# A change to a kernel

A Trainium2 kernel in raw Bass. Each change is traced through the code before it is run; then its result is given, and at the end why.

## The inputs

From the reference program:

~~~python
kernel_name = 'mk_prb_d2_jaxref_r8_069a81'
~~~

The reference program's inputs, by name, type and shape:

~~~text
L0_attn_x: float32 [1, 2048, 128]
L0_attn_Wq: float32 [128, 128]
L0_attn_Wk: float32 [128, 128]
L0_attn_Wv: float32 [128, 128]
L0_attn_Wo: float32 [128, 128]
L0_attn_bo: float32 [128]
L0_ffn_Wqkv: float32 [6, 128, 3072]
L0_ffn_q_scale: float32 [6, 64]
L0_ffn_k_scale: float32 [6, 64]
L0_ffn_Wo: float32 [6, 1024, 128]
L0_ffn_ln_g: float32 [6, 128]
L0_ffn_ln_b: float32 [6, 128]
L0_ffn_W1: float32 [6, 128, 682]
L0_ffn_b1: float32 [6, 682]
L0_ffn_W2: float32 [6, 341, 128]
L0_ffn_b2: float32 [6, 128]
L1_attn_theta_log: float32 [64]
L1_attn_nu_log: float32 [64]
L1_attn_gamma_log: float32 [64]
L1_attn_B_re: float32 [64, 128]
L1_attn_B_im: float32 [64, 128]
L1_attn_C_re: float32 [128, 64]
L1_attn_C_im: float32 [128, 64]
L1_attn_D: float32 [128]
L1_ffn_fast_b: float32 [16, 16]
L1_ffn_w_fc: float32 [512, 128]
L1_ffn_w_proj: float32 [128, 512]
L1_ffn_u: float32 [512, 16]
L1_ffn_v: float32 [16, 128]
L1_ffn_gate: float32 []
~~~

## The kernel

This version passes the check below. Parts that the changes do not touch are left out, as marked.

~~~python
from contextlib import ExitStack
import concourse.bass as bass
import numpy as np
from concourse import mybir
F32 = mybir.dt.float32
BF16 = mybir.dt.bfloat16
F32R = mybir.dt.float32r
I32 = mybir.dt.int32
HI_BITS = -4096
ALU = mybir.AluOpType
ACT = mybir.ActivationFunctionType
AX = mybir.AxisListType
P = 128
T = 2048
D = 128
NT = T // P
NG = 4
# ... lines 18 to 22 left out
WIN = 32
INNER = HEADS * DH
FF = int(D * 4 * 2 / 3)
# ... lines 26 to 29 left out
UNITS = NT * UT
BODY = 8
WCH = 2 * INNER // BANK
LAG = 5
# ... lines 34 to 39 stand in the diff
def program(nc, a, out):
    ctx = ExitStack()
    with ctx:
        def sb(name, shape, dt=F32):
            return ctx.enter_context(nc.sbuf_tensor(name, shape, dt))
        def sem(name):
            return ctx.enter_context(nc.semaphore(name))
        PS = ctx.enter_context(nc.psum_tensor("PS", [P, 8, BANK], F32))
# ... lines 48 to 51 left out
        ident = sb("ident", [P, P])
# ... lines 53 to 55 left out
        loaded_x = sem("loaded_x")
        loaded_const = sem("loaded_const")
        const_ready = sem("const_ready")
        ident_ready = sem("ident_ready")
        a_w = sb("a_w", [P, 4 * D])
        a_bo = sb("a_bo", [P, 1])
        a_maskf = sb("a_maskf", [P, 2, 2 * P])
# ... lines 63 to 68 stand in the diff
        l_fb = sb("l_fb", [16, 16])
        l_ut = sb("l_ut", [16, 512])
        l_v = sb("l_v", [16, D])
        loaded_a = sem("loaded_a")
        loaded_l = sem("loaded_l")
        wqkv = sb("wqkv", [P, 3 * INNER])
        wo = sb("wo", [P, HEADS // 2, D])
        w1 = sb("w1", [P, 2 * FF])
        w2 = sb("w2", [P, len(FCH), D])
# ... lines 78 to 83 left out
        loaded_tab, loaded_qkv, loaded_wo, loaded_mlp = (sem(n) for n in
                                                        ("loaded_tab", "loaded_qkv", "loaded_wo", "loaded_mlp"))
        w_hi = sb("w_hi", [P, 2 * INNER], F32R)
        w_lo = sb("w_lo", [P, 2 * INNER], F32R)
        w_cut = [sb(f"w_cut{i}", [P, BANK], I32) for i in range(2)]
        w_cut_ready, w_hi_ready, w_lo_ready = (sem(n) for n in ("w_cut_ready", "w_hi_ready", "w_lo_ready"))
        w = dict(PS=PS, XT=XT, XN=XN, X0=X0, X1=X1, ident=ident, ident_bf=ident_bf, mean_w=mean_w, eps_c=eps_c,
# ... lines 91 to 97 stand in the diff
        stage_norm_input(nc, a, w)
        stage_mixed_attention(nc, a, w)
        stage_layers(nc, a, w)
        stage_last_layer(nc, a, w, out)
def stage_norm_input(nc, a, m):
    PS, XT, XN, X0, X1 = m["PS"], m["XT"], m["XN"], m["X0"], m["X1"]
    with ExitStack() as ctx:
        def sb(name, shape, dt=F32):
            return ctx.enter_context(nc.sbuf_tensor(name, shape, dt))
        def sem(name):
            return ctx.enter_context(nc.semaphore(name))
        xin = sb("xin", [P, NT, D])
        sqr = sb("sqr", [P, T])
        turned = sem("turned")
        xt_ready = sem("xt_ready")
        mean_done = sem("mean_done")
        centred = sem("centred")
        squared = sem("squared")
        var_done = sem("var_done")
        logged = sem("logged")
        rstd_ready = sem("rstd_ready")
        xn_ready = sem("xn_ready")
        x0_set = sem("x0_set")
        x0_shifted = sem("x0_shifted")
        block = ctx.enter_context(nc.Block())
        @block.sync
        def _(sp):
            sp.dma_start(m["ident"][:, :], a["c_ident"]).then_inc(m["loaded_const"], 16)
# ... lines 126 to 137 left out
            sp.dma_start(flat(m["wo"][:, :, :]), a["l_wo"][0, :, :]).then_inc(m["loaded_wo"], 16)
            sp.dma_start(m["w1"][:, :], a["L0_ffn_W1"][0, :, :]).then_inc(m["loaded_mlp"], 16)
            sp.dma_start(flat(m["w2"][:, :, :]), a["l_w2"][0, :, :]).then_inc(m["loaded_mlp"], 16)
            sp.dma_start(m["par"][:, :], a["l_par"][0, :, :]).then_inc(m["loaded_mlp"], 16)
            for t, n in ((m["l_vec"], "l_vec"), (m["l_gate"], "l_gate"), (m["l_b"], "l_b"), (m["l_ct"], "l_ct"),
                         (m["l_fb"], "L1_ffn_fast_b"), (m["l_ut"], "l_ut"), (m["l_v"], "L1_ffn_v")):
                sp.dma_start(t[:, :], a[n]).then_inc(m["loaded_l"], 16)
            sp.dma_start(m["l_w"][:, :, :], a["l_w"]).then_inc(m["loaded_l"], 16)
        @block.gpsimd
        def _(pool):
            pool.memset(m["mean_w"][:, :], 1.0 / D).then_inc(m["const_ready"], 1)
# ... lines 149 to 168 left out
        def _(act):
            for g in range(NG):
                act.wait_ge(turned, 4 * g + 4)
                act.activation(XT[:, g * GT:(g + 1) * GT], PS[:, g, :], ACT.Copy).then_inc(xt_ready, 1)
# ... lines 173 to 176 left out
            def upper_w(c):
                act.wait_ge(m["w_cut_ready"], c + 1)
                act.activation(m["w_hi"][:, c * BANK:(c + 1) * BANK], m["w_cut"][c % 2][:, :].bitcast(F32), ACT.Copy)\
                   .then_inc(m["w_hi_ready"], 1)
# ... lines 181 to 184 left out
            act.activation(sqr[:, :], flat(PS[:, 0:4, :]), ACT.Ln, bias=m["eps_c"][:, 0:1]).then_inc(logged, 1)
            act.wait_ge(logged, 1)
            for h in range(2):
                half = sqr[:, h * T // 2:(h + 1) * T // 2]
                act.activation(half, half, ACT.Exp, scale=-0.5).then_inc(rstd_ready, 1)
            upper_w(2)
            upper_w(3)
            for g in range(NG):
                act.wait_ge(xn_ready, g + 1)
                act.activation(X0[64:128, PAD + 1 + g * GT:PAD + 1 + (g + 1) * GT],
                               XN[64:128, g * GT:(g + 1) * GT], ACT.Copy).then_inc(x0_shifted, 1)
        @block.vector
        def _(dve):
            dve.wait_ge(m["loaded_const"], 16)
            dve.tensor_copy(m["ident_bf"][:, :], m["ident"][:, :]).then_inc(m["ident_ready"], 1)
            for g in range(NG):
                dve.wait_ge(mean_done, g + 1)
                dve.tensor_tensor(XN[:, g * GT:(g + 1) * GT], XT[:, g * GT:(g + 1) * GT], PS[:, 4 + g, :],
                                  ALU.subtract).then_inc(centred, 1)
            def layernorm():
                dve.wait_ge(m["const_ready"], 4)
                for g in range(NG):
                    cols = slice(g * GT, (g + 1) * GT)
                    dve.wait_ge(rstd_ready, 1 + g // 2)
                    dve.tensor_tensor(XN[:, cols], XN[:, cols], sqr[:, cols], ALU.mult).then_inc(xn_ready, 1)
# ... lines 210 to 214 left out
            for c in range(WCH):
                w = m["wqkv"][:, c * BANK:(c + 1) * BANK]
                cut = m["w_cut"][c % 2]
                if c >= 2:
                    dve.wait_ge(m["w_hi_ready"], c - 1)
                dve.tensor_scalar(cut[:, :], w.bitcast(I32), HI_BITS, None, ALU.bitwise_and)\
                   .then_inc(m["w_cut_ready"], 1)
                dve.wait_ge(m["w_cut_ready"], c + 1)
                dve.tensor_tensor(m["w_lo"][:, c * BANK:(c + 1) * BANK], w, cut[:, :].bitcast(F32), ALU.subtract)\
                   .then_inc(m["w_lo_ready"], 1)
            layernorm()
def stage_mixed_attention(nc, a, m):
    PS, XT, XN, maskf, bmask = m["PS"], m["XT"], m["XN"], m["a_maskf"], m["a_bmask"]
    LH, E = 4, 8
# ... lines 229 to 233 left out
    PB = PS[0:LW, 1, :]
    SCO = PS[:, 2:4, :].rearrange("p b n -> p (b n)").rearrange("p (h n) -> p h n", h=LH)
    PTB = PS[:, 4:6, :].rearrange("p b n -> p (b n)")
# ... lines 237 to 239 left out
    OL = PS[:, 6, 2 * P + GW:2 * P + GW + LH * (E + 1)].rearrange("p (h e) -> p h e", h=LH)
    CX = PS[0:GW, 7, 0:GW + 1]
    with ExitStack() as ctx:
        def sb(name, shape, dt=F32):
            return ctx.enter_context(nc.sbuf_tensor(name, shape, dt))
        def sem(name):
            return ctx.enter_context(nc.semaphore(name))
# ... lines 247 to 303 left out
        def _(pe):
            def slot(b, k, on_):
                if on_(0):
# ... lines 307 to 311 left out
                    for h in range(LH):
                        last = pe.matmul(PB[:, h * P:(h + 1) * P], wq_z[:, h, :], x, start=True, stop=True)
                    last.then_inc(S["pe_proj"], 1)
                if on_(2):
# ... lines 316 to 318 left out
                    for h in range(LH):
                        for c in range(2):
                            last = pe.transpose(PTB[:, (2 * h + c) * P:(2 * h + c + 1) * P],
# ... lines 322 to 334 left out
                def scores(hs):
# ... lines 336 to 340 left out
                    for h in hs:
                        for c in range(2):
                            last = pe.matmul(SCO[:, h, c * P:(c + 1) * P], qz[j % 2][:, h, :],
# ... lines 344 to 369 left out
                if on_(2):
# ... lines 371 to 373 left out
                    for h in range(LH):
                        for c in range(2):
                            last = pe.matmul(OL[:, h, :], pt[:, (2 * h + c) * P:(2 * h + c + 1) * P],
# ... lines 377 to 438 left out
        def _(dve):
            def heads(x, n=GH):
                return x.rearrange("p (h e) -> p h e", h=n)
            def slot(b, k, on_):
# ... lines 443 to 448 left out
                def context(j, i):
# ... lines 450 to 456 left out
                    dve.reciprocal(cr[:, :], cd[:, :]).then_inc(S["dve_cra"], 1)
                    dve.wait_ge(S["dve_cra"], nb)
                    dve.scalar_tensor_tensor(out=cn[(i + 1) % 2][:, :], in0=cx[:, 0:GW], scalar=cr[:, 0:1],
                                             in1=bmask[:, :], op0=ALU.mult, op1=ALU.mult).then_inc(S["dve_cn"], 1)
                if on_(1):
# ... lines 462 to 465 left out
                    dve.tensor_reduce(mx[:, :], SCO, AX.X, ALU.max).then_inc(S["dve_mx"], 1)
                    dve.wait_ge(S["dve_mx"], n)
                    dve.wait_ge(S["act_ex"], n - 1)
                    dve.tensor_tensor(sm[:, :, :], SCO, mx[:, :].unsqueeze(2).to_broadcast([P, LH, 2 * P]),
                                      ALU.subtract).then_inc(S["dve_sm"], 1)
                if on_(0):
# ... lines 472 to 474 left out
                    dve.tensor_reduce(qs[i][:, :], heads(qe[i][:, :]), AX.X, ALU.add).then_inc(S["dve_qs"], 1)
                    dve.wait_ge(S["dve_qs"], n)
                    dve.wait_ge(S["pool_qf"], n - 2)
                    dve.reciprocal(qi[i][:, :], qs[i][:, :]).then_inc(S["dve_qi"], 1)
# ... lines 479 to 481 left out
                    dve.scalar_tensor_tensor(out=kf[i][:, :], in0=ke[i][:, :], scalar=1.0, in1=kp[i][:, :],
                                             op0=ALU.min, op1=ALU.add).then_inc(S["dve_kf"], 1)
# ... lines 484 to 487 left out
                if on_(1):
# ... lines 489 to 491 left out
                    dve.tensor_copy(oc[j % 4][:, LW:D], OG).then_inc(S["dve_og"], 1)
                if on_(2):
                    j = k - 2
                    n = n_(b, j)
                    dve.reciprocal(oi[:, :], OL[:, :, E]).then_inc(S["dve_oi"], 1)
# ... lines 497 to 500 left out
                if on_(3):
                    j = k - 3
                    cols = bass.ds(b * (TB * P) + j * P, P)
                    dve.scalar_tensor_tensor(out=XT[:, cols], in0=CT, scalar=m["a_bo"][:, 0:1], in1=XT[:, cols],
                                             op0=ALU.add, op1=ALU.add).then_inc(S["dve_xt"], 1)
# ... lines 506 to 516 left out
        def _(pool):
            def heads(x):
                return x.rearrange("p (h e) -> p h e", h=GH)
            def slot(b, k, on_):
                n = n_(b, k)
                i = k % 2
                if on_(0):
                    pool.wait_ge(S["pe_proj"], n - 2)
                    pool.tensor_tensor(xs[i][:, :], XN[:, bass.ds(b * (TB * P) + k * P, P)],
                                       ones[:, 0:1].to_broadcast([P, P]), ALU.mult).then_inc(S["pool_xs"], 1)
# ... lines 527 to 550 left out
            for v in vl:
                last = pool.memset(v[:, :, :], 1.0)
            last.then_inc(zeroed, 1)
            pool.wait_ge(zeroed, 1)
            pool.wait_ge(m["loaded_a"], 64)
            for h in range(LH):
                last = pool.tensor_copy(wq_z[:, h, h * E:(h + 1) * E], m["a_w"][:, h * E:(h + 1) * E])
            last.then_inc(zeroed, 1)
            pool.wait_ge(zeroed, 2)
            tiles(pool, slot)
def stage_layers(nc, a, m):
    PS, X0, X1 = m["PS"], m["X0"], m["X1"]
# ... lines 563 to 567 left out
    w_cut_ready, w_hi_ready, w_lo_ready = m["w_cut_ready"], m["w_hi_ready"], m["w_lo_ready"]
    QK = [PS[:, 0, :], PS[:, 1, :]]
    VB = PS[:, 2, :]
    TR = PS[:, 3, :]
    PO = PS[:, 4, :]
    SO = PS[:, 5:7, :]
    SC, OC, OE = 0, 2 * 2 * WIN, DH + 1
    AC = PS[:, 7, 0:P]
# ... lines 576 to 578 left out
    with ExitStack() as ctx:
        def sb(name, shape, dt=F32):
            return ctx.enter_context(nc.sbuf_tensor(name, shape, dt))
        def sem(name):
            return ctx.enter_context(nc.semaphore(name))
# ... lines 584 to 607 left out
        on = [sb(f"on{i}", [P, 2, 2, DH]) for i in range(2)]
        xc = sb("xc", [P, T])
        sqt = sb("sqt", [P, P])
        ve = sb("ve", [P, 1])
# ... lines 612 to 617 stand in the diff
            "sq_ready", "v_ready", "qkt_ready", "po_ready", "p_ready",
            "ss_ready", "qn_ready", "cm_ready", "qr_ready", "ri_ready", "on_ready", "mx_ready", "sm_ready",
            "kp_ready", "sg_ready", "rn_ready", "rs_ready")}
        S = unit_sems
        x_cut_ready, x_hi_ready, x_lo_ready = (sem(n) for n in ("x_cut_ready", "x_hi_ready", "x_lo_ready"))
        x_staged, tab_ready, lay_ready, x1_ready = (sem(n) for n in ("x_staged", "tab_ready", "lay_ready", "x1_ready"))
        mean_done, centred, squared, var_done, var_ready, rstd_ready, spread, scaled, xn_ready = (
            sem(n) for n in ("f_mean_done", "f_centred", "f_squared", "f_var_done", "f_var_ready", "f_rstd_ready",
                             "f_spread", "f_scaled", "f_xn_ready"))
        ha_done, hg_done, gl_ready, h_ready, mo_done, x0_ready = (
            sem(n) for n in ("ha_done", "hg_done", "gl_ready", "h_ready", "mo_done", "x0_ready"))
# ... lines 629 to 639 left out
        def layer_slots(eng, slot, l, after=None):
# ... lines 641 to 654 left out
        def _(sp):
# ... lines 656 to 658 left out
            def load_wo(l):
                sp.dma_start(flat(wo[:, :, :]), a["l_wo"][bass.ds(l, 1), :, :].rearrange("o p n -> p (o n)"))\
# ... lines 661 to 676 left out
        def _(pe):
# ... lines 678 to 684 left out
            def slot(l, b, k, on_):
# ... lines 686 to 698 left out
                def values(windows):
# ... lines 700 to 702 left out
                    for w in windows:
                        for h in range(2):
                            last = pe.matmul(VB[64 * h:64 * h + 64, w * P:(w + 1) * P],
# ... lines 706 to 711 left out
                if on_(3) or on_(4):
                    pe.wait_ge(S["po_ready"], n_po(l, b, k) - 1)
                    last = None
                    if on_(3):
                        j = k - 3
                        pe.wait_ge(S["p_ready"], n_unit(l, b, j))
                        for p in range(2):
                            last = pe.transpose(PO[:, p * P:(p + 1) * P], pr[j % 2][:, p, :], m["ident"][:, :])
                    if on_(4):
                        j = k - 4
                        pe.wait_ge(S["on_ready"], n_unit(l, b, j))
                        for p in range(2):
                            last = pe.transpose(PO[:, (2 + p) * P:(3 + p) * P],
                                                on[j % 2][:, p, :, :].rearrange("p a b -> p (a b)"), m["ident"][:, :])
                    last.then_inc(S["po_done"], 1)
                if on_(5):
# ... lines 728 to 732 left out
                    for p in range(2):
                        last = pe.matmul(AC, wo[:, 2 * g + p, :], po[(k - 1) % 2][:, (2 + p) * P:(3 + p) * P],
                                         start=(g == 0 and p == 0), stop=(g == UT - 1 and p == 1))
                    last.then_inc(S["wo_done"], 1)
                if on_(2):
# ... lines 738 to 740 left out
                    for p in range(4):
                        last = pe.transpose(TR[:, p * P:(p + 1) * P], qr[j % 2][:, p * P:(p + 1) * P], m["ident"][:, :])
                    last.then_inc(S["tr_done"], 1)
# ... lines 744 to 767 left out
                if on_(3):
                    j = k - 3
                    for p in range(2):
                        for w in range(4):
                            for h in range(2):
                                rows = slice(64 * h, 64 * h + 64)
                                last = pe.matmul(SO[WIN * w:WIN * w + WIN, h, OC + p * OE:OC + (p + 1) * OE],
# ... lines 775 to 782 left out
                if on_(2):
                    j = k - 2
                    g = j % UT
                    for p in range(2):
                        for w in range(4):
                            for h in range(2):
                                rows = slice(64 * h, 64 * h + 64)
                                last = pe.matmul(SO[WIN * w:WIN * w + WIN, h, SC + p * 64:SC + (p + 1) * 64],
# ... lines 791 to 804 left out
            def outp(l, g):
# ... lines 806 to 810 left out
                for c, (o, n) in enumerate(FCH):
                    last = pe.matmul(PS[:, 6 + g % 2, :], w2[0:n, c, :], hb[g % 2][c][0:n, :],
# ... lines 813 to 864 left out
        def _(act):
# ... lines 866 to 908 left out
            def upper_w(l, c):
                act.wait_ge(w_cut_ready, l * WCH + (c + 1))
                act.wait_ge(S["qk_done"], n_unit(l, 0, -1))
                act.activation(w_hi[:, c * BANK:(c + 1) * BANK], w_cut[c % 2][:, :].bitcast(F32), ACT.Copy)\
                   .then_inc(w_hi_ready, 1)
# ... lines 914 to 943 left out
        def _(dve):
# ... lines 945 to 954 left out
            def halve_x(l, b, t):
# ... lines 956 to 962 left out
                dve.tensor_tensor(x_lo[t % 2][:, :], x, x_cut[:, :].bitcast(F32), ALU.subtract).then_inc(x_lo_ready, 1)
            def halve_w(l, c):
# ... lines 965 to 967 left out
                dve.wait_ge(w_hi_ready, n - 2)
                dve.tensor_scalar(w_cut[c % 2][:, :], w.bitcast(I32), HI_BITS, None, ALU.bitwise_and)\
                   .then_inc(w_cut_ready, 1)
                dve.wait_ge(w_cut_ready, n)
                dve.wait_ge(S["qk_done"], n_unit(l, 0, -1))
                dve.tensor_tensor(w_lo[:, c * BANK:(c + 1) * BANK], w, w_cut[c % 2][:, :].bitcast(F32), ALU.subtract)\
                   .then_inc(w_lo_ready, 1)
            def centre(mu, n, c0):
                dve.wait_ge(mean_done, n)
                static = isinstance(c0, int)
                dve.tensor_tensor(xc[:, slice(c0, c0 + P) if static else bass.ds(c0, P)],
                                  X1[:, slice(PAD + c0, PAD + c0 + P) if static else bass.ds(c0 + PAD, P)],
                                  mu, ALU.subtract).then_inc(centred, 1)
            def variance(va, n):
                dve.wait_ge(var_done, n)
                dve.wait_ge(rstd_ready, n - 1)
                dve.tensor_scalar(ve[:, :], va, LN_EPS, None, ALU.add).then_inc(var_ready, 1)
            def scale(rb, n, cols):
                dve.wait_ge(spread, n)
                dve.wait_ge(squared, n)
                dve.tensor_tensor(xc[:, cols], xc[:, cols], rb, ALU.mult).then_inc(scaled, 1)
# ... lines 989 to 993 left out
            def slot(l, b, k, on_):
                sc = SO[:, :, SC:SC + P].rearrange("p h (r e) -> p h r e", r=2)
                o = SO[:, :, OC:OC + 2 * OE].rearrange("p h (r e) -> p h r e", e=OE)
                if on_(3):
                    j = k - 3
                    dve.wait_ge(S["s_done"], n_unit(l, b, j))
                    dve.tensor_reduce(mx[j % 2][:, :, :], sc, AX.X, ALU.max).then_inc(S["mx_ready"], 1)
                if on_(4):
                    j = k - 4
                    dve.wait_ge(S["pv_done"], n_unit(l, b, j))
                    dve.reciprocal(ri[j % 2][:, :, :], o[:, :, :, DH]).then_inc(S["ri_ready"], 1)
# ... lines 1005 to 1017 left out
                if on_(4):
# ... lines 1019 to 1021 left out
                    dve.tensor_tensor(on[j % 2][:, :, :, :].rearrange("p r h e -> p h r e"), o[:, :, :, 0:DH],
                                      ri[j % 2][:, :, :].unsqueeze(3).to_broadcast([P, 2, 2, DH]), ALU.mult)\
                       .then_inc(S["on_ready"], 1)
                if on_(2):
# ... lines 1026 to 1030 left out
                    dve.tensor_tensor(qr[j % 2][:, :], cm[j % 2][:, :], rs[j % 2][:, :], ALU.add)\
                       .then_inc(S["qr_ready"], 1)
                if on_(1):
# ... lines 1034 to 1038 left out
                    dve.tensor_tensor(heads(qn[i][:, :]), heads(QK[i]),
                                      rn[i][:, :].unsqueeze(2).to_broadcast([P, 8, DH]), ALU.mult)\
# ... lines 1041 to 1044 left out
                    for s in range(2):
                        last = dve.tensor_tensor(
                            heads(cm[i][:, 256 * s:256 * s + 256]), heads(qn[i][:, 256 * s:256 * s + 256]),
                            tab[(j // UT) % 2][:, 2 * s, :].unsqueeze(1).to_broadcast([P, 4, DH]), ALU.mult)
                    last.then_inc(S["cm_ready"], 1)
                if on_(0):
                    n = n_unit(l, b, k)
                    dve.wait_ge(S["sq_ready"], n)
                    dve.tensor_reduce(ss[k % 2][:, :], heads(sq[k % 2][:, :]), AX.X, ALU.add)\
# ... lines 1054 to 1062 left out
                if on_(5) and k % UT == 0:
                    j = k - 5
                    dve.wait_ge(S["wo_done"], n_unit(l, b, j))
                    t0 = b * (2 * P) + (j // UT) * P + PAD
                    for h in range(2):
# ... lines 1068 to 1073 stand in the diff
                for g in range(NG):
                    for c, (o, n) in enumerate(FCH):
                        i = 3 * g + c
                        dve.wait_ge(ha_done, l * (NG * 3) + (i + 1))
# ... lines 1078 to 1080 left out
                        dve.scalar_tensor_tensor(out=hb[g % 2][c][0:n, :], in0=PS[0:n, 2 * c, :],
                                                 scalar=par[0:n, 3 + c:3 + c + 1], in1=gl[i % 2][0:n, :],
                                                 op0=ALU.add, op1=ALU.mult).then_inc(h_ready, 1)
                        if i == 0:
                            variance(VA_E, last_tile)
                        if i == 2:
                            cols = slice((NT - 1) * P, NT * P)
                            scale(RB_E, last_tile, cols)
# ... lines 1089 to 1094 stand in the diff
                            halve_x(l + 1, 0, 0)
                if more:
                    first_slot(slot, l + 1)
                residual(l, NG - 1)
            def residual(l, g):
                dve.wait_ge(mo_done, l * NG + (g + 1))
                for h in range(2):
                    r = slice(64 * h, 64 * h + 64)
                    c0 = PAD + h + g * GT
                    dve.scalar_tensor_tensor(out=X0[r, c0:c0 + GT], in0=PS[r, 6 + g % 2, :], scalar=par[r, 2:3],
                                             in1=X1[r, c0:c0 + GT], op0=ALU.add, op1=ALU.add)\
                       .then_inc(x0_ready, 1)
            def layer(l, more):
                layer_slots(dve, slot, l)
                dve.wait_ge(loaded_mlp, l * 48 + 48)
                mlp(l, more)
# ... lines 1111 to 1116 left out
        def _(pool):
# ... lines 1118 to 1121 left out
            for q in qkt:
                last = pool.memset(q[:, 2:4, P:P + WIN], 0.0)
            last.then_inc(lay_ready, 1)
            pool.wait_ge(lay_ready, 1)
            pool.wait_ge(ready, 3)
            def stage(l, b, t):
                if not (isinstance(b, int) and b == 0 and t < 2):
                    pool.wait_ge(S["v_done"], n_unit(l, b, (t - 1) * UT - 1))
                pool.tensor_tensor(xs[t % 2][:, :], X0[:, bass.ds(b * (2 * P) + t * P, WIN + P)],
                                   ones[:, 0:1].to_broadcast([P, WIN + P]), ALU.mult).then_inc(x_staged, 1)
            def table(l, b, t):
                if not (isinstance(b, int) and b == 0 and t < 2):
                    pool.wait_ge(S["cm_ready"], n_unit(l, b, (t - 1) * UT - 1))
                pool.tensor_tensor(
                    tab[t % 2][:, :, :].rearrange("p (s c) e -> p s (c e)", s=2),
                    lay4[:, :].rearrange("p (s n) -> p s n", s=2),
                    rot[:, bass.ds(b * 2 + t, 1), :].to_broadcast([P, 2, 2 * DH]), ALU.mult).then_inc(tab_ready, 1)
# ... lines 1139 to 1142 left out
            def slot(l, b, k, on_):
                if k % UT == 3 and on_(8):
                    deviation(n_ln(l, b, k))
                if on_(1):
# ... lines 1147 to 1152 left out
                    for s in range(2):
                        for h in range(2):
# ... lines 1155 to 1157 left out
                            last = pool.tensor_tensor(
                                part(rs[i], h), part(qn[i], 1 - h),
                                tab[(j // UT) % 2][:, 2 * s + 1, 32 * h:32 * h + 32].unsqueeze(1)
                                .to_broadcast([P, 4, 32]), ALU.mult)
                    last.then_inc(S["rs_ready"], 1)
                if on_(0):
# ... lines 1164 to 1168 left out
                    pool.tensor_tensor(qkt[g][:, 2:4, 0:WIN], qkt[g][:, 2:4, P:P + WIN],
                                       kshift[:, 0:1].unsqueeze(2).to_broadcast([P, 2, WIN]), ALU.mult)\
# ... lines 1171 to 1178 left out
            def start(l, first):
# ... lines 1180 to 1182 left out
                pool.tensor_tensor(lay4[:, :], xpos[:, :], qks[:, bass.ds(l, 1), :].rearrange("p o n -> p (o n)"),
                                   ALU.mult).then_inc(lay_ready, 1)
# ... lines 1185 to 1188 left out
            def layer(l, more):
# ... lines 1190 to 1192 left out
                if more:
                    start(l + 1, False)
            start(0, True)
# ... lines 1196 to 1211 stand in the diff
            return ctx.enter_context(nc.sbuf_tensor(name, shape, dt))
        def sem(name):
            return ctx.enter_context(nc.semaphore(name))
        sqr = sb("l_sqr", [P, T])
# ... lines 1216 to 1228 stand in the diff
        ang = sb("l_ang", [P, 2])
        rev = sb("l_rev", [P, 2])
        sc2 = sb("l_sc2", [P, 2])
        ab = sb("l_ab", [P, 2])
        bs = sb("l_bs", [P, D])
        bt = sb("l_bt", [P, D])
        cs = sb("l_cs", [P, D])
# ... lines 1236 to 1239 left out
        yo = sb("l_yo", [P, NT, D])
        x1_set, v_step, a_step, p_step = sem("l_x1_set"), sem("l_v_step"), sem("l_a_step"), sem("l_p_step")
        mean_done, centred, squared, var_done, logged, rstd_ready, xn_ready = (
# ... lines 1243 to 1250 stand in the diff
        h_done, relu_ready, rr_ready, y_done, yd_ready, yt_ready, back_done, yo_ready, stored = (
            sem("l_" + n) for n in ("h_done", "relu_ready", "rr_ready", "y_done", "yd_ready", "yt_ready",
                                    "back_done", "yo_ready", "stored"))
# ... lines 1254 to 1259 left out
        def hidden_after(n):
            return range(n, n + 1) if n < NG * FC else range(0)
# ... lines 1262 to 1266 left out
                             yo[:, 4 * g:4 * g + 4, :]).then_inc(stored, 16)
            sp.wait_ge(stored, 16 * NG)
        @block.tensor
# ... lines 1270 to 1280 stand in the diff
                  .then_inc(var_done, 1)
                if g == 1:
# ... lines 1283 to 1293 stand in the diff
                pe.matmul(PS[:, 4 + g, :], bt[:, :], XN[:, g * GT:(g + 1) * GT], start=True, stop=True)\
                  .then_inc(bu_done, 1)
            pe.wait_ge(wlr_ready, 1)
            def hidden(i):
                g, c = i // FC, i % FC
                if i >= 2:
                    pe.wait_ge(relu_ready, i - 1)
                pe.matmul(PS[:, 6 + i % 2, :], wtt[:, c, :], XN[:, g * GT:(g + 1) * GT], start=True, stop=True)\
# ... lines 1302 to 1306 left out
            for n, (s, g) in enumerate(scan):
# ... lines 1308 to 1327 left out
            for g in range(NG):
                cols = slice(g * GT, (g + 1) * GT)
                pe.matmul(PS[:, g, :], cs[:, :], hs[:, cols], start=True, stop=False)
                pe.wait_ge(rr_ready, FC * (g + 1))
                for c in range(FC):
                    last = pe.matmul(PS[:, g, :], wtt[:, FC + c, :], rr[:, c, cols], start=False, stop=(c == FC - 1))
                last.then_inc(y_done, 1)
            for g in range(NG):
                pe.wait_ge(yt_ready, g + 1)
                for n in range(4 * g, 4 * g + 4):
                    last = pe.transpose(PS[:, 4 + g, (n % 4) * P:(n % 4 + 1) * P], yt[:, n * P:(n + 1) * P],
                                        m["ident"][:, :])
                last.then_inc(back_done, 1)
# ... lines 1341 to 1354 stand in the diff
                   .then_inc(squared, 1)
            act.wait_ge(bt_done, 1)
            act.activation(bt[:, :], PS[:, 0, 0:P], ACT.Copy).then_inc(a_step, 1)
            act.wait_ge(var_done, NG)
            act.activation(sqr[:, :], flat(PS[:, 4:8, :]), ACT.Ln, bias=m["eps_c"][:, 0:1]).then_inc(logged, 1)
            act.wait_ge(logged, 1)
# ... lines 1361 to 1369 stand in the diff
            for n, (s, g) in enumerate(scan):
                if g == NG - 1 and s < STEPS - 1:
                    act.wait_ge(pow_done, s + 1)
                    act.activation(la[:, s + 1, :], PS[:, 5, 0:2 * P], ACT.Copy).then_inc(pow_ready, 1)
                for i in hidden_after(n):
                    act.wait_ge(h_done, i + 1)
                    act.activation(rr[:, i % FC, i // FC * GT:(i // FC + 1) * GT], PS[:, 6 + i % 2, :], ACT.Relu)\
                       .then_inc(relu_ready, 1)
            for g in range(NG):
                act.wait_ge(back_done, g + 1)
                act.activation(yo[:, 4 * g:4 * g + 4, :].rearrange("p n d -> p (n d)"), PS[:, 4 + g, :], ACT.Copy)\
                   .then_inc(yo_ready, 1)
        @block.gpsimd
        def _(pool):
            for i in range(NG * FC):
                g, c = i // FC, i % FC
                r = rr[:, c, g * GT:(g + 1) * GT]
                pool.wait_ge(relu_ready, i + 1)
                pool.tensor_tensor(r, r, r, ALU.mult).then_inc(rr_ready, 1)
        @block.vector
        def _(dve):
            for g in range(NG):
                for h in range(2):
                    r = slice(64 * h, 64 * h + 64)
# ... lines 1394 to 1399 stand in the diff
                ins.then_inc(v_step, 1)
                dve.wait_ge(v_step, step[0])
            dve.wait_ge(lam_exp, 2)
            chain(dve.tensor_scalar(ang[:, 0:1], ex[:, 1:2], 1.0 / TWO_PI, None, ALU.mult))
            chain(dve.tensor_scalar(ang[:, 1:2], ex[:, 1:2], 1.0 / TWO_PI, 0.25, ALU.mult, ALU.add))
            chain(dve.tensor_scalar(ang[:, :], ang[:, :], ROUND, ROUND, ALU.add, ALU.subtract))
            for i in range(2):
                chain(dve.scalar_tensor_tensor(out=rev[:, i:i + 1], in0=ang[:, i:i + 1], scalar=-TP_HI,
                                               in1=ex[:, 1:2], op0=ALU.mult, op1=ALU.add))
            chain(dve.scalar_tensor_tensor(out=rev[:, :], in0=ang[:, :], scalar=-TP_LO, in1=rev[:, :],
                                           op0=ALU.mult, op1=ALU.add))
            chain(dve.tensor_scalar(rev[:, 1:2], rev[:, 1:2], float(np.pi / 2), None, ALU.add))
            dve.tensor_scalar(rev[:, :], rev[:, :], PI_F, -PI_F, ALU.min, ALU.max).then_inc(lam_sin, 1)
            for g in range(NG):
                cols = slice(g * GT, (g + 1) * GT)
                dve.wait_ge(mean_done, g + 1)
                dve.tensor_tensor(XN[:, cols], XT[:, cols], PS[:, g, :], ALU.subtract).then_inc(centred, 1)
            dve.tensor_scalar(bs[:, :], m["l_b"][:, :], ex[:, 2:3], None, ALU.mult).then_inc(bt_ready, 1)
            dve.wait_ge(lam_exp, 3)
            chain(dve.tensor_scalar(ab[:, 0:1], sc2[:, 1:2], ex[:, 3:4], None, ALU.mult))
            chain(dve.tensor_scalar(ab[:, 1:2], sc2[:, 0:1], ex[:, 3:4], m["l_vec"][:, 3:4], ALU.mult, ALU.mult))
            for h in range(2):
                chain(dve.tensor_scalar(sj[:, 64 * h:64 * h + 64], m["ident"][:, 64 - 64 * h:128 - 64 * h], ab[:, 1:2],
                                        None, ALU.mult))
            dve.scalar_tensor_tensor(out=la[:, 0, 0:P], in0=m["ident"][:, :], scalar=ab[:, 0:1], in1=sj[:, :],
                                     op0=ALU.mult, op1=ALU.add).then_inc(lam_set, 1)
# ... lines 1426 to 1454 stand in the diff
                if s == 0:
                    dve.wait_ge(bu_ready, NG)
                dve.wait_ge(sh_done, n + 1)
                dve.tensor_tensor(hs[:, cols], PS[:, n % 4, 0:(g + 1) * GT - lo], hs[:, cols], ALU.add)\
                   .then_inc(hs_ready, 1)
            for g in range(NG):
                cols = slice(g * GT, (g + 1) * GT)
                dve.wait_ge(y_done, g + 1)
                dve.scalar_tensor_tensor(out=tmp[g % 2][:, :], in0=XN[:, cols], scalar=m["l_vec"][:, 4:5],
                                         in1=PS[:, g, :], op0=ALU.mult, op1=ALU.add).then_inc(yd_ready, 1)
                dve.wait_ge(yd_ready, g + 1)
                dve.tensor_tensor(yt[:, cols], XT[:, cols], tmp[g % 2][:, :], ALU.add).then_inc(yt_ready, 1)
# ... lines 1467 to 1554 left out
~~~

## The check

Each version is built for the chip and then run in the instruction-level simulator with its race detector on. The run must end, and the outputs must be finite and agree with the reference within bounds. A version can fail by a data race, a semaphore race, a deadlock, NaN or inf, wrong values, a read of memory that it has not written, or a refusal by the build. The simulator fills memory that was never written with NaN and refuses most reads of bytes that still belong to an earlier tile. The race detector takes semaphore waits and drains, with what follows from them, as order. Queue order serves between TensorE's matmuls and transposes, except in the row-tile case below; on another engine it does not order a compute instruction's write after an earlier compute instruction's read, whatever the distance. It also counts as data races, when nothing orders them, two engines on one PSUM bank and 32-partition quadrant, reads included; two matmuls from different row tiles of one tiling mode into one bank and quadrant; and two Pool instructions in which different Q7 cores both read or both write the same 16 partitions, the cores being counted from each operand's start partition. A wait on an engine's compute instruction covers its earlier compute instructions. Most reads of SBUF or PSUM bytes last written under another tensor's name are refused, padding included.

## Change 1, to the kernel above

~~~diff
--- before.py
+++ after.py
@@ -34,6 +34,9 @@
 CREDIT = 8
 MASKED = -1.0e30
 LN_EPS = 1e-5
+ROUND = 12582912.0
+FH = 512
+FC = FH // P
 NPAR = 3 + 2 * len(FCH)
 def flat(ap):
     return ap.rearrange("p a b -> p (a b)")
@@ -63,6 +66,8 @@
         a_bmask = sb("a_bmask", [96, 96])
         l_w = sb("l_w", [P, 8, P])
         l_vec = sb("l_vec", [P, 5])
+        l_wfin = sb("l_wfin", [P, 8, P])
+        l_wfin_ready = sem("l_wfin_ready")
         l_gate = sb("l_gate", [P, 1])
         l_b = sb("l_b", [P, D])
         l_ct = sb("l_ct", [P, D])
@@ -91,7 +96,8 @@
                       loaded_x=loaded_x, loaded_const=loaded_const, const_ready=const_ready,
                       ident_ready=ident_ready, a_w=a_w, a_bo=a_bo,
                       a_maskf=a_maskf, a_bmask=a_bmask, w_hi=w_hi, w_lo=w_lo, w_cut=w_cut,
-                      w_cut_ready=w_cut_ready, w_hi_ready=w_hi_ready, w_lo_ready=w_lo_ready, l_w=l_w, l_vec=l_vec, l_gate=l_gate, l_b=l_b,
+                      w_cut_ready=w_cut_ready, w_hi_ready=w_hi_ready, w_lo_ready=w_lo_ready,
+                      l_w=l_w, l_wfin=l_wfin, l_wfin_ready=l_wfin_ready, l_vec=l_vec, l_gate=l_gate, l_b=l_b,
                       l_ct=l_ct, l_fb=l_fb, l_ut=l_ut, l_v=l_v, loaded_a=loaded_a, loaded_l=loaded_l, wqkv=wqkv, wo=wo, w1=w1,
                       w2=w2, par=par, qks=qks, xpos=xpos, rot=rot, kshift=kshift, maskf=maskf,
                       loaded_tab=loaded_tab, loaded_qkv=loaded_qkv, loaded_wo=loaded_wo, loaded_mlp=loaded_mlp)
@@ -612,6 +618,12 @@
         rl = sb("rl", [P, 1])
         gl = [sb(f"gl{i}", [P, GT]) for i in range(2)]
         hb = [[sb(f"hb{i}_{c}", [P, GT]) for c in range(len(FCH))] for i in range(2)]
+        wsum = sb("wsum", [P, 2 * FC])
+        wsc = sb("wsc", [P, 2 * FC])
+        wsr = sb("wsr", [P, 2 * FC])
+        ptot = sb("ptot", [P, 1])
+        wfin = m["l_wfin"]
+        scale_step, scale_ready, tern_step = sem("scale_step"), sem("scale_ready"), sem("tern_step")
         ready = sem("ready")
         unit_sems = {n: sem("u_" + n) for n in (
             "qk_done", "v_done", "tr_done", "pv_done", "s_done", "wo_done", "po_done",
@@ -1068,6 +1080,22 @@
                         r = slice(64 * h, 64 * h + 64)
                         dve.tensor_tensor(X1[r, bass.ds(t0 + h, P)], AC[r, :], X0[r, bass.ds(t0 + h, P)], ALU.add)\
                            .then_inc(x1_ready, 1)
+            def ternary_scales():
+                step = [0]
+                def chain(ins):
+                    step[0] += 1
+                    ins.then_inc(scale_step, 1)
+                    dve.wait_ge(scale_step, step[0])
+                dve.wait_ge(m["loaded_l"], 16 * 8)
+                lw = m["l_w"]
+                chain(dve.scalar_tensor_tensor(out=wfin[:, :, :], in0=lw[:, :, :], scalar=-1.0, in1=lw[:, :, :],
+                                               op0=ALU.mult, op1=ALU.max))
+                chain(dve.tensor_reduce(wsum[:, :], wfin[:, :, :], AX.X, ALU.add))
+                chain(dve.tensor_reduce(ptot[:, :], wsum[:, FC:2 * FC], AX.X, ALU.add))
+                chain(dve.tensor_scalar(wsc[:, 0:FC], wsum[:, 0:FC], 1.0 / D, 1e-5, ALU.mult, ALU.max))
+                chain(dve.tensor_scalar(wsc[:, FC:2 * FC], ptot[:, 0:1].to_broadcast([P, FC]), 1.0 / FH, 1e-5,
+                                        ALU.mult, ALU.max))
+                dve.reciprocal(wsr[:, :], wsc[:, :]).then_inc(scale_ready, 1)
             def mlp(l, more):
                 last_tile = l * NT + (NT + CREDIT)
                 centre(MU_E, last_tile, (NT - 1) * P)
@@ -1089,6 +1117,8 @@
                             affine(l, last_tile, cols)
                         if c == 0 and g > 0:
                             residual(l, g - 1)
+                        if not more and i == 3:
+                            ternary_scales()
                         if more and i in (3, 5, 7, 9):
                             halve_w(l + 1, i // 2 - 1)
                         if more and i == 8:
@@ -1196,16 +1226,28 @@
             with pool.Fori(0, DEPTH - 1) as l:
                 layer(l, True)
             layer(DEPTH - 1, False)
+            pool.wait_ge(scale_ready, 1)
+            lw, wide = m["l_w"], [P, 2 * FC, P]
+            steps = (
+                lambda: pool.tensor_tensor(wfin[:, :, :], lw[:, :, :], wsr[:, :].unsqueeze(2).to_broadcast(wide),
+                                           ALU.mult),
+                lambda: pool.tensor_scalar(wfin[:, :, :], wfin[:, :, :], ROUND, None, ALU.add),
+                lambda: pool.tensor_scalar(wfin[:, :, :], wfin[:, :, :], ROUND, None, ALU.subtract),
+                lambda: pool.tensor_scalar(wfin[:, :, :], wfin[:, :, :], -1.0, 1.0, ALU.max, ALU.min),
+                lambda: pool.tensor_tensor(wfin[:, :, :], wfin[:, :, :], lw[:, :, :], ALU.subtract),
+                lambda: pool.tensor_tensor(wfin[:, :, :], wfin[:, :, :], lw[:, :, :], ALU.add))
+            for n, op in enumerate(steps):
+                op().then_inc(tern_step, 1)
+                pool.wait_ge(tern_step, n + 1)
+            pool.tensor_tensor(wfin[:, :, :], wfin[:, :, :], wsc[:, :].unsqueeze(2).to_broadcast(wide), ALU.mult)\
+                .then_inc(m["l_wfin_ready"], 1)
 def stage_last_layer(nc, a, m, out):
     PS, XT, XN, X0 = m["PS"], m["XT"], m["XN"], m["X0"]
     HID = 64
-    FH = 512
-    FC = FH // P
     STEPS = T.bit_length() - 1
     TWO_PI = 2.0 * np.pi
     TP_HI = float(np.float32(6.28125))
     TP_LO = float(np.float32(TWO_PI - 6.28125))
-    ROUND = 12582912.0
     PI_F = float(np.nextafter(np.float32(np.pi), np.float32(0)))
     with ExitStack() as ctx:
         def sb(name, shape, dt=F32):
@@ -1216,13 +1258,6 @@
         hs = sb("l_hs", [P, T])
         rr = sb("l_rr", [P, FC, T])
         lw = m["l_w"]
-        wabs = sb("l_wabs", [P, 2 * FC, P])
-        wt = sb("l_wt", [P, 2 * FC, P])
-        wsum = sb("l_wsum", [P, 2 * FC])
-        wsc = sb("l_wsc", [P, 2 * FC])
-        wsr = sb("l_wsr", [P, 2 * FC])
-        ptot = sb("l_ptot", [P, 1])
-        wfin = sb("l_wfin", [P, 2 * FC, P])
         wtt = sb("l_wtt", [P, 2 * FC, P])
         t1 = sb("l_t1", [16, FH])
         ex = sb("l_ex", [P, 4])
@@ -1243,8 +1278,8 @@
             sem("l_" + n) for n in ("mean_done", "centred", "squared", "var_done", "logged", "rstd_ready", "xn_ready"))
         lam_exp, lam_sin, lam_set, pow_done, pow_ready = (
             sem("l_" + n) for n in ("lam_exp", "lam_sin", "lam_set", "pow_done", "pow_ready"))
-        babs, wfin_ready, wt_done, wt_ready, bt_done, bt_ready, t1_done, t1_ready, lr_done, wlr_ready = (
-            sem("l_" + n) for n in ("babs", "wfin_ready", "wt_done", "wt_ready", "bt_done", "bt_ready",
+        wt_done, wt_ready, bt_done, bt_ready, t1_done, t1_ready, lr_done, wlr_ready = (
+            sem("l_" + n) for n in ("wt_done", "wt_ready", "bt_done", "bt_ready",
                                     "t1_done", "t1_ready", "lr_done", "wlr_ready"))
         c_ready, bu_done, bu_ready, sh_done, hs_ready = (
             sem("l_" + n) for n in ("c_ready", "bu_done", "bu_ready", "sh_done", "hs_ready"))
@@ -1270,11 +1305,19 @@
         def _(pe):
             pe.wait_ge(m["loaded_l"], 16 * 8)
             pe.matmul(PS[0:16, 4, :], m["l_fb"][:, :], m["l_ut"][:, :], start=True, stop=True).then_inc(t1_done, 1)
-            pe.wait_ge(x1_set, 2 * NG)
-            for g in range(NG):
+            pe.wait_ge(m["l_wfin_ready"], 1)
+            for c in range(2 * FC):
+                last = pe.transpose(PS[:, 6 + c // 4, (c % 4) * P:(c % 4 + 1) * P], m["l_wfin"][:, c, :],
+                                    m["ident"][:, :])
+            last.then_inc(wt_done, 1)
+            pe.wait_ge(t1_ready, 1)
+            pe.matmul(PS[:, 5, :], m["l_v"][:, :], t1[:, :], start=True, stop=True).then_inc(lr_done, 1)
+            for g in range(NG):
+                pe.wait_ge(x1_set, 2 * g + 2)
                 pe.matmul(PS[:, g, :], m["mean_w"][:, :], XT[:, g * GT:(g + 1) * GT], start=True, stop=True)\
                   .then_inc(mean_done, 1)
-            pe.wait_ge(t1_ready, 1)
+            pe.wait_ge(wt_ready, 1)
+            pe.wait_ge(wlr_ready, 1)
             for g in range(NG):
                 pe.wait_ge(squared, g + 1)
                 pe.matmul(PS[:, 4 + g, :], m["mean_w"][:, :], sqr[:, g * GT:(g + 1) * GT], start=True, stop=True)\
@@ -1283,11 +1326,6 @@
                     pe.wait_ge(centred, NG)
                     pe.wait_ge(bt_ready, 1)
                     pe.transpose(PS[:, 0, 0:P], bs[:, :], m["ident"][:, :]).then_inc(bt_done, 1)
-            pe.matmul(PS[:, 1, :], m["l_v"][:, :], t1[:, :], start=True, stop=True).then_inc(lr_done, 1)
-            pe.wait_ge(wfin_ready, 1)
-            for c in range(2 * FC):
-                last = pe.transpose(PS[:, 2 + c // 4, (c % 4) * P:(c % 4 + 1) * P], wfin[:, c, :], m["ident"][:, :])
-            last.then_inc(wt_done, 1)
             pe.wait_ge(a_step, 1)
             for g in range(NG):
                 pe.wait_ge(xn_ready, g + 1)
@@ -1341,14 +1379,16 @@
         @block.scalar
         def _(act):
             act.wait_ge(m["loaded_l"], 16 * 8)
+            act.wait_ge(t1_done, 1)
+            act.activation(t1[:, :], PS[0:16, 4, :], ACT.Copy, scale=m["l_gate"][0:16, 0:1]).then_inc(t1_ready, 1)
             act.activation(ex[:, 0:3], m["l_vec"][:, 0:3], ACT.Exp).then_inc(lam_exp, 1)
             act.wait_ge(lam_exp, 1)
             act.activation(ex[:, 3:4], ex[:, 0:1], ACT.Exp, scale=-1.0).then_inc(lam_exp, 1)
-            act.activation(wabs[:, :, :], lw[:, :, :], ACT.Abs).then_inc(babs, 1)
             act.wait_ge(lam_sin, 1)
             act.activation(sc2[:, :], rev[:, :], ACT.Sin).then_inc(lam_exp, 1)
-            act.wait_ge(t1_done, 1)
-            act.activation(t1[:, :], PS[0:16, 4, :], ACT.Copy, scale=m["l_gate"][0:16, 0:1]).then_inc(t1_ready, 1)
+            act.wait_ge(wt_done, 1)
+            act.activation(wtt[:, :, :].rearrange("p c n -> p (c n)"), flat(PS[:, 6:8, :]), ACT.Copy)\
+               .then_inc(wt_ready, 1)
             for g in range(NG):
                 act.wait_ge(centred, g + 1)
                 act.activation(sqr[:, g * GT:(g + 1) * GT], XN[:, g * GT:(g + 1) * GT], ACT.Square)\
@@ -1361,9 +1401,6 @@
             for h in range(2):
                 half = sqr[:, h * T // 2:(h + 1) * T // 2]
                 act.activation(half, half, ACT.Exp, scale=-0.5).then_inc(rstd_ready, 1)
-            act.wait_ge(wt_done, 1)
-            act.activation(wtt[:, :, :].rearrange("p c n -> p (c n)"), flat(PS[:, 2:4, :]), ACT.Copy)\
-               .then_inc(wt_ready, 1)
             for g in range(NG):
                 act.wait_ge(bu_done, g + 1)
                 act.activation(hs[:, g * GT:(g + 1) * GT], PS[:, 4 + g, :], ACT.Copy).then_inc(bu_ready, 1)
@@ -1394,6 +1431,10 @@
                     c0 = g * GT
                     dve.tensor_tensor(XT[r, c0:c0 + GT], XT[r, c0:c0 + GT],
                                       X0[r, PAD + h + c0:PAD + h + c0 + GT], ALU.add).then_inc(x1_set, 1)
+            dve.wait_ge(lr_done, 1)
+            dve.wait_ge(wt_ready, 1)
+            w = wtt[:, 0:FC, :].rearrange("p c n -> p (c n)")
+            dve.tensor_tensor(w, w, PS[:, 5, :], ALU.add).then_inc(wlr_ready, 1)
             step = [0]
             def chain(ins):
                 step[0] += 1
@@ -1426,29 +1467,10 @@
             dve.scalar_tensor_tensor(out=la[:, 0, P:2 * P], in0=m["ident"][:, :], scalar=ab[:, 0:1], in1=sj[:, :],
                                      op0=ALU.mult, op1=ALU.subtract).then_inc(lam_set, 1)
             dve.tensor_scalar(cs[:, :], m["l_ct"][:, :], m["l_vec"][:, 3:4], None, ALU.mult).then_inc(c_ready, 1)
-            dve.wait_ge(babs, 1)
-            chain(dve.tensor_reduce(wsum[:, :], wabs[:, :, :], AX.X, ALU.add))
-            chain(dve.tensor_reduce(ptot[:, :], wsum[:, FC:2 * FC], AX.X, ALU.add))
-            chain(dve.tensor_scalar(wsc[:, 0:FC], wsum[:, 0:FC], 1.0 / D, 1e-5, ALU.mult, ALU.max))
-            chain(dve.tensor_scalar(wsc[:, FC:2 * FC], ptot[:, 0:1].to_broadcast([P, FC]), 1.0 / FH, 1e-5,
-                                    ALU.mult, ALU.max))
-            chain(dve.reciprocal(wsr[:, :], wsc[:, :]))
-            wide = [P, 2 * FC, P]
-            chain(dve.tensor_tensor(wt[:, :, :], lw[:, :, :], wsr[:, :].unsqueeze(2).to_broadcast(wide), ALU.mult))
-            chain(dve.tensor_scalar(wt[:, :, :], wt[:, :, :], ROUND, ROUND, ALU.add, ALU.subtract))
-            chain(dve.tensor_scalar(wt[:, :, :], wt[:, :, :], -1.0, 1.0, ALU.max, ALU.min))
-            chain(dve.tensor_tensor(wt[:, :, :], wt[:, :, :], lw[:, :, :], ALU.subtract))
-            chain(dve.tensor_tensor(wt[:, :, :], wt[:, :, :], lw[:, :, :], ALU.add))
-            dve.tensor_tensor(wfin[:, :, :], wt[:, :, :], wsc[:, :].unsqueeze(2).to_broadcast(wide), ALU.mult)\
-               .then_inc(wfin_ready, 1)
             for g in range(NG):
                 cols = slice(g * GT, (g + 1) * GT)
                 dve.wait_ge(rstd_ready, 1 + g // 2)
                 dve.tensor_tensor(XN[:, cols], XN[:, cols], sqr[:, cols], ALU.mult).then_inc(xn_ready, 1)
-            dve.wait_ge(lr_done, 1)
-            dve.wait_ge(wt_ready, 1)
-            w = wtt[:, 0:FC, :].rearrange("p c n -> p (c n)")
-            dve.tensor_tensor(w, w, PS[:, 1, :], ALU.add).then_inc(wlr_ready, 1)
             for n, (s, g) in enumerate(scan):
                 lo = max(g * GT, 1 << s)
                 cols = slice(lo, (g + 1) * GT)
~~~

### Trace

1. Hunks in order.
   - Module level: `ROUND`, `FH=512`, `FC=4`.
   - `program`: SBUF `l_wfin` [128,8,128] F32 (4096 B per partition) and semaphore `l_wfin_ready`, both put in the dict.
   - `stage_layers`: `wsum`, `wsc`, `wsr` (32 B each), `ptot`, and semaphores `scale_step`, `scale_ready`, `tern_step`.
   - DVE: function `ternary_scales`, called at `not more and i == 3`.
   - Pool: after the last layer, seven operations on `wfin`, the last one incrementing `l_wfin_ready`.
   - `stage_last_layer`: the old buffers and `babs`/`wfin_ready` go.
   - PE: transposes move to banks 6 and 7, the `l_v` product moves to bank 5, both ahead of the means; waits on `wt_ready` and `wlr_ready` come before the variances.
   - ACT: the `t1` copy moves first, and the `wtt` copy moves to just after the Sin.
   - DVE: the `wlr_ready` add moves to just after the X1 additions; the scale and ternary chain goes.

2. Scales on DVE. Is `l_w` loaded? In the input stage SP issues seven small tables and then `l_w`, each +16 on `loaded_l`, 8 transfers in all. `dve.wait_ge(m["loaded_l"], 16 * 8)` needs all 128, so the full count means the data has landed. The chain then runs with these values:
   - `scale_step` 1: |w| into `wfin`, as max(-w, w).
   - 2: `wsum` [128,8].
   - 3: `ptot` from columns 4:8.
   - 4 and 5: the halves of `wsc`.

   Each is waited for before the next. The reciprocal reads `wsc` after value 5 and raises `scale_ready` to 1. With `not more` a Python condition and i == 3 met once (g=1, c=0), it is traced once, in the peeled layer. `scale_step` therefore starts at 0 and is incremented nowhere else in the printed text.

3. Ternary steps on Pool. `pool.wait_ge(scale_ready, 1)` covers DVE's earlier `wfin`, `wsum` and `wsc` writes, since a wait on a compute instruction covers that engine's earlier compute instructions. The six steps raise `tern_step` 1 to 6, each waited for, so each in-place pass is ordered. The final multiply reads `wfin` and `wsc` in SBUF. No operand lies in PSUM, which GpSimd cannot reach. The rounding is now two instructions, with the intermediate stored as fp32, which keeps the same rounding. Every byte of `wfin` is written before it is read, and under one name.

4. Space. `stage_layers` grows by 4096 + 100 B or so per partition. The total cannot be formed, because many declarations are left out, so nothing is concluded from it.

5. PSUM banks in the last stage. PE writes bank 4 (partitions 0:16), then banks 6 and 7 after `l_wfin_ready`, then bank 5 after `t1_ready`, then banks 0 to 3 for the means.
   - Could the variance into bank 4 meet the `t1` read? `pe.wait_ge(t1_ready, 1)` comes earlier on PE.
   - Bank 5 is read by the DVE add, and banks 6 and 7 by the ACT copy. `pe.wait_ge(wt_ready, 1)` and `pe.wait_ge(wlr_ready, 1)` stand before the variance loop.
   - `bs` is transposed into bank 0 after `centred` reaches 4, so DVE's read of bank 0 is over.
   - The `bu` product into bank 4+g follows `xn_ready`, which follows `rstd_ready` and `logged`.

   The banks are kept apart.

6. Means. `pe.wait_ge(x1_set, 2 * g + 2)`: DVE increments per g and h, so g=0 needs 2, g=1 needs 4 and g=3 needs 8. Both halves of XT for column group g are in by then.

7. Do the new waits close a cycle across the queues? ACT in order:
   - wait `t1_done`, copy `t1`, `t1_ready`=1;
   - Exp (`lam_exp`=1);
   - wait, Exp (`lam_exp`=2);
   - `act.wait_ge(lam_sin, 1)`;
   - Sin (`lam_exp`=3);
   - `act.wait_ge(wt_done, 1)`;
   - copy to `wtt`, `wt_ready`=1.

   DVE in order:
   - eight additions (`x1_set`=8);
   - `dve.wait_ge(lr_done, 1)`;
   - `dve.wait_ge(wt_ready, 1)`;
   - the add raising `wlr_ready`;
   - `dve.wait_ge(lam_exp, 2)`;
   - the `ang`/`rev` chain;
   - the clamp `.then_inc(lam_sin, 1)`.

8. Values at that point. `t1_done`=1, `t1_ready`=1 and `lam_exp`=2. PE has passed `l_wfin_ready`, so `wt_done`=1 and `lr_done`=1. DVE passes `lr_done` and stands at `wt_ready` >= 1, which is 0. ACT stands at `lam_sin` >= 1, which is 0. The `wt_ready` increment lies behind ACT's `lam_sin` wait, and the `lam_sin` increment lies behind DVE's `wt_ready` wait.

9. Could another instruction raise either? Both are the stage's own semaphores. The printed text has one increment of `wt_ready` (the `wtt` copy) and one of `lam_sin` (the `rev` clamp). Before the change, DVE's `wt_ready` wait stood after the layer norm, well after `lam_sin`, so no cycle existed. The move put it ahead of the whole lambda chain. The Trainium skill's overview says each engine has its own instruction stream and that engines synchronize only through semaphores; each stream runs in order, so neither can step over its blocked wait.

10. The rest of the machine. PE finishes the four means (`mean_done`=4) and stops at `pe.wait_ge(wt_ready, 1)`. Pool's `relu_ready` waits and SP's waits for the output never finish. The hang does not depend on timing.

11. Weighing. The earlier stages' new accesses are each ordered by `scale_step`, `scale_ready` and `tern_step`, and the new bank uses are separated by waits. The cycle between ACT at `lam_sin` and DVE at `wt_ready` is certain on every schedule. The unseen space total is the only rival. The forecast is a deadlock in the last stage.

Verdict before the run: it deadlocks (chance of passing: 2 in 100).

### Result

The version deadlocked.

~~~text
DeadlockException: Deadlock detected!
simulate(): machine quiescent with 41 timeline(s) still parked — deadlock:
  core 0 I-10064: parked on SemWait { wait: SyncWait { sync_type: semaphore, id: 250, ant_name: Some("l_yo_ready"), wait_mode: sem_ge_imm, wait_value: Some(1), wait_reg: None }, receive_overhead_ns: 0 }
  core 0 I-10097: parked on SemWait { wait: SyncWait { sync_type: semaphore, id: 231, ant_name: Some("l_wt_ready"), wait_mode: sem_ge_imm, wait_value: Some(1), wait_reg: None }, receive_overhead_ns: 12 }
  core 0 I-10356: parked on SemWait { wait: SyncWait { sync_type: semaphore, id: 226, ant_name: Some("l_lam_sin"), wait_mode: sem_ge_imm, wait_value: Some(1), wait_reg: None }, receive_overhead_ns: 8 }
[cut]
~~~

## Trying a fix

Steps 7 to 9 found this: I-10356 is parked on `l_lam_sin` >= 1, the ACT wait, and I-10097 on `l_wt_ready` >= 1, at DVE or PE. The message is cut after three waits. ACT must copy `wtt` before it waits for `lam_sin`, which keeps the early DVE add.

~~~diff
--- before.py
+++ after.py
@@ -1385,9 +1385,9 @@
             act.wait_ge(lam_exp, 1)
             act.activation(ex[:, 3:4], ex[:, 0:1], ACT.Exp, scale=-1.0).then_inc(lam_exp, 1)
-            act.wait_ge(lam_sin, 1)
-            act.activation(sc2[:, :], rev[:, :], ACT.Sin).then_inc(lam_exp, 1)
             act.wait_ge(wt_done, 1)
             act.activation(wtt[:, :, :].rearrange("p c n -> p (c n)"), flat(PS[:, 6:8, :]), ACT.Copy)\
                .then_inc(wt_ready, 1)
+            act.wait_ge(lam_sin, 1)
+            act.activation(sc2[:, :], rev[:, :], ACT.Sin).then_inc(lam_exp, 1)
             for g in range(NG):
                 act.wait_ge(centred, g + 1)
~~~

`wt_done` needs only `l_wfin_ready`, and `lr_done` only `t1_ready`, which ACT raises first. DVE then passes `wt_ready`, adds and reaches the clamp, so ACT gets `lam_sin`. `lam_exp` still counts 1, 2, 3. Bank 5 is read by DVE and banks 6 and 7 by ACT, and PE waits for both before the variances. No space is added. The remaining risk is a fault in the last stage that the hang hid. Chance of passing: 90 in 100.

The patched version passed the check.

The run confirms that the cycle is gone and that no second fault lay behind it in the simulator; the patched version was not run on a chip. The patch cures the fault. It gives up only the Sin's place ahead of the `wtt` copy. Moving the DVE add behind the clamp would also break the cycle. "`lr_done` only `t1_ready`" is false: that product also stands behind PE's `loaded_l` and `l_wfin_ready` waits.

## Why change 1 failed

A wait is never met if the only instruction that can meet it stands behind a wait for a signal that the waiter sends only after its own wait. The rule comes from the code's own waits together with the Trainium skill's account of hangs, which lists unsatisfiable semaphore waits as a cause. Before the change, DVE waited for the `wtt` copy only after the layer norm, when the clamp had long been issued. A chip would hang as well (not run).

The trace in hindsight. The forecast was right. Steps 7 and 8 decided it, by writing out both queues in order, and step 9 closed it by counting the increments; these three hold. Step 4 left the space total open because declarations are left out; the result settles it, since the version was built and reached the simulator. The orders argued in steps 2, 3 and 5 stand unchanged in the patched version, which passed.

To carry over. When a wait is moved earlier on one engine, list what that engine now signals only after it, and check that the engine which must satisfy the wait does not itself wait for one of those signals first, directly or through another engine.
